# A change to a kernel

A Trainium2 kernel in raw Bass. Each change is traced through the code before it is run; then its result is given, and at the end why.

## The inputs

The reference program's inputs, by name, type and shape:

~~~text
x: float32 [4, 512, 256]
ctx_1024: float32 [4, 1024, 256]
mask_BxSxS2_bf1: bool [4, 512, 1024]
L0_xattn_w_sim: float32 [768]
L0_xattn_b_sim: float32 [1]
L0_xattn_W_qv: float32 [1024, 256]
L0_xattn_b_qv: float32 [256]
L0_ffn_gate_w: float32 [12, 256]
L0_ffn_expert_bias: float32 [12]
L0_ffn_w1: float32 [8, 512, 256]
L0_ffn_w2: float32 [8, 256, 512]
L1_xattn_Wq: float32 [256, 256]
L1_xattn_Wkv: float32 [256, 512]
L1_xattn_Wo: float32 [256, 256]
L1_ffn_Wg: float32 [256, 8]
L1_ffn_alpha: float32 [8]
L1_ffn_ln_w: float32 [8, 256]
L1_ffn_ln_b: float32 [8, 256]
L1_ffn_fc1_w: float32 [8, 256, 1024]
L1_ffn_fc1_b: float32 [8, 1024]
L1_ffn_fc2_w: float32 [8, 1024, 256]
L1_ffn_fc2_b: float32 [8, 256]
~~~

## The kernel

This version passes the check below. Parts that the changes do not touch are left out, as marked.

~~~python
from contextlib import ExitStack
import numpy as np
import concourse.bass as bass
from concourse import mybir
F32 = mybir.dt.float32
BF16 = mybir.dt.bfloat16
F32R = mybir.dt.float32r
I32 = mybir.dt.int32
U8 = mybir.dt.uint8
ALU = mybir.AluOpType
ACT = mybir.ActivationFunctionType
AX = mybir.AxisListType
# ... lines 13 to 17 left out
TB = S // P
# ... lines 19 to 64 left out
def variance(nc, m, dve, stat, cols=slice(0, T), steps=0):
    mean_e, m2_e, mean_o, m2_o = (m.bn[:, cols, k] for k in (1, 2, 4, 5))
    nc.vector.tensor_tensor(m.mean2[:, cols], mean_e, mean_o, ALU.add).then_inc(stat, 1)
    nc.vector.tensor_tensor(m.diff[:, cols], mean_e, mean_o, ALU.subtract).then_inc(stat, 1)
    nc.vector.tensor_tensor(m.m2[:, cols], m2_e, m2_o, ALU.add).then_inc(stat, 1)
    dve.wait_ge(stat, steps + 3)
    nc.vector.tensor_scalar(m.mean[:, cols], m.mean2[:, cols], 0.5, None, ALU.mult).then_inc(stat, 1)
    nc.vector.scalar_tensor_tensor(m.dd[:, cols], m.diff[:, cols], 0.25, m.diff[:, cols], ALU.mult, ALU.mult).then_inc(stat, 1)
    dve.wait_ge(stat, steps + 5)
    nc.vector.scalar_tensor_tensor(m.var[:, cols], m.m2[:, cols], 1.0 / D, m.dd[:, cols], ALU.mult, ALU.add).then_inc(stat, 1)
def inverse_std(nc, m, dve, stat, sqrt_done, cols=slice(0, T), steps=0, roots=1):
    dve.wait_ge(sqrt_done, roots)
    nc.vector.reciprocal(m.rstd[:, cols], m.std[:, cols]).then_inc(stat, 1)
    dve.wait_ge(stat, steps + 7)
def stats_chain(nc, m, dve, stat, sqrt_done, cols=slice(0, T), steps=0, roots=1):
    variance(nc, m, dve, stat, cols, steps)
    inverse_std(nc, m, dve, stat, sqrt_done, cols, steps, roots)
# ... lines 82 to 89 left out
def attention0(nc, m, dram):
    with ExitStack() as ctx:
# ... lines 92 to 133 left out
        names = ("bn_done head_in x_in0 x_in1 wsim_in const_in w_in raw_in00 raw_in01 raw_in10 raw_in11 stat sqrt_done "
# ... lines 135 to 145 left out
        with nc.Block() as block:
# ... lines 147 to 181 left out
            def _(pe):
# ... lines 183 to 217 left out
                def values(b, pair, part):
                    q = b % 2
                    pe.wait_ge(s["pt_lo"], (b * TB + pair * 2 + 2) * 2)
                    if pair == 0 and part == 0:
# ... lines 222 to 226 left out
                    js = range(part * (JC // 2), (part + 1) * (JC // 2))
                    for k in range(KD):
                        ks = slice(k * P, (k + 1) * P)
                        mm = three_passes([(cn_hi[q][:, j, ks], cn_lo[q][:, j, ks], pt_hi[:, j, ts], pt_lo[:, j, ts])
                                           for j in js], av[:, k * S + ts.start:k * S + ts.stop], part == 0, part == 1)
                    if pair and part:
# ... lines 233 to 326 left out
            def _(act):
                def root(cols, steps):
                    act.wait_ge(s["stat"], steps)
                    nc.scalar.activation(m.std[:, cols], m.var[:, cols], ACT.Sqrt,
                                         bias=m.const[:, C_EPS:C_EPS + 1]).then_inc(s["sqrt_done"], 1)
# ... lines 332 to 409 left out
            def _(dve):
# ... lines 411 to 458 left out
                def add_projection(p):
                    dve.wait_ge(s["bias_added"], p + 1)
                    for half in range(2):
                        dve.wait_ge(s["proj_done"], 2 * p + half + 1)
                        xs = m.x[:, p * TB + 2 * half:p * TB + 2 * half + 2, :]
                        nc.vector.tensor_tensor(xs, xs, ex[:, half * 512:(half + 1) * 512].rearrange("p (t d) -> p t d", d=D),
# ... lines 465 to 471 left out
                stats_chain(nc, m, dve, s["stat"], s["sqrt_done"], FIRST, 0, 1)
# ... lines 473 to 482 left out
                stats_chain(nc, m, dve, s["stat"], s["sqrt_done"], REST, 7, 2)
# ... lines 484 to 549 left out
                        norm_enc(b + 2)
                    add_projection(p)
            @block.gpsimd
            def _(pool):
                def split_low(n, hi, lo):
                    for half in range(2):
                        split_low_half(n, hi, lo, half)
                def split_low_half(n, hi, lo, half):
                    pool.wait_ge(s["raw_hi"], n * 2 + half + 1)
                    nc.gpsimd.tensor_tensor(parts_of(lo, half), raw_of(n, half), parts_of(hi, half),
                                            ALU.subtract).then_inc(s["raw_lo"], 1)
                def normal(b, t):
                    g = b * TB + t
                    pool.wait_ge(s["inv_done"], g + 1)
                    apart(m, pool)
                    nc.gpsimd.tensor_scalar(prob[t % 2][:], prob[t % 2][:], rinv[:, g:g + 1], 1.0,
                                            ALU.mult, ALU.mult).then_inc(s["prob_ready"], 1)
                def add_bias(b):
                    pool.wait_ge(s["enc_ready"], b * TB + TB)
                    xs = m.x[:, b * TB:(b + 1) * TB, :]
                    nc.gpsimd.tensor_tensor(xs, xs, bqv[:].unsqueeze(1).broadcast_to([P, TB, D]), ALU.add).then_inc(s["bias_added"], 1)
                nc.gpsimd.memset(zero[:], 0.0).then_inc(s["zero_ready"], 1)
                pool.wait_ge(s["raw_lo"], KD)
                split_low_half(1, cn_hi[0], cn_lo[0], 0)
                normal(0, 0)
                normal(0, 1)
                normal(0, 2)
                pool.wait_ge(s["raw_lo"], 2 * KD)
                split_low_half(2, ct_hi[1], ct_lo[1], 0)
                normal(0, 3)
                pool.wait_ge(s["w_in"], 64)
                add_bias(0)
                for b in range(1, B + 1):
                    p, now, more, q = b - 1, b < B, b < B - 1, b % 2
                    if now:
                        normal(b, 0)
                        if b == 1:
                            pool.wait_ge(s["raw_lo"], 3 * KD)
                        split_low(2 * b + 1, cn_hi[q], cn_lo[q])
                        normal(b, 1)
                        if more:
                            split_low(2 * b + 2, ct_hi[1 - q], ct_lo[1 - q])
                        normal(b, 2)
                    pool.wait_ge(s["hq_a"], p + 1)
                    pool.wait_ge(s["hq_d"], p + 1)
                    nc.gpsimd.tensor_tensor(prod_t[:], enc_t[p % 3][:], hq_t[:], ALU.mult).then_inc(s["prod_ready"], 1)
                    if now:
                        normal(b, 3)
                        add_bias(b)
def attention1(nc, m, dram):
    with ExitStack() as ctx:
        sem = lambda n: nc.alloc_semaphore(name=n)
        sb = lambda n, s, d=F32: ctx.enter_context(nc.sbuf_tensor("c_" + n, s, d))
        ps = lambda n, s: ctx.enter_context(nc.psum_tensor("c_" + n, s, F32))
        xn = m.rows
        xn_hi, xn_lo = (sb(f"xn_{p}", [P, KD, S], F32R) for p in ("hi", "lo"))
        ctx_t = m.stage
        ctx_hi, ctx_lo = (a[:, 0:4, :].rearrange("p (k h) j -> p k (h j)", k=KD) for a in (m.split_hi, m.split_lo))
        wkv_hi, wkv_lo = (a[:, 4:6, :] for a in (m.split_hi, m.split_lo))
        wq_hi, wq_lo = (a[:, 6, :].rearrange("p (k d) -> p k d", k=KD) for a in (m.split_hi, m.split_lo))
        mask = sb("mask", [P, TB, M], U8)
        minf = sb("minf", [P, TB, M], BF16)
        q_hi, q_lo = (sb(f"q_{p}", [P, KD, S], F32R) for p in ("hi", "lo"))
        k_hi, k_lo = (sb(f"k_{p}", [P, KD, M], F32R) for p in ("hi", "lo"))
        v2 = sb("v2", [P, JC, H, 2 * HD], F32R)
        prob = [sb(f"prob{q}", [P, M]) for q in range(4)]
        pt_hi, pt_lo = ([sb(f"pt_{p}{q}", [P, JC, S], F32R) for q in range(2)] for p in ("hi", "lo"))
        att_part = sb("att_part", [P, S])
        att_t = sb("att_t", [P, KD, S])
        att_odd = sb("att_odd", [P, 2 * P])
        wo = sb("wo", [P, KD, D])
        nmax = sb("nmax", [P, 4])
        rsum = sb("rsum", [P, 4])
        rinv = sb("rinv", [P, 4])
        tiles = lambda a: a.rearrange("p (t d) -> p t d", d=D)
        y_of = [(xn[:], tiles(ctx_t[:])), (tiles(prob[0][:]), tiles(prob[1][:])), (tiles(prob[2][:]), tiles(prob[3][:])),
                (tiles(att_t[:].rearrange("p k s -> p (k s)")), xn[:])]
        cols = lambda b, more=1: slice(b * TB, (b + more) * TB)
        sc = [ps(f"sc{q}", [P, M]) for q in range(2)]
        tp = [ps(f"tp{q}", [P, S]) for q in range(2)]
# ... lines 630 to 636 stand in the diff
        UP = 2 * TB
        PIECES = 2 * KD
        def three(a_hi, a_lo, b_hi, b_lo):
            return (a_hi, b_hi), (a_hi, b_lo), (a_lo, b_hi)
        def unit(b, u, side):
            return (b * UP + u) * 2 + side
        def ctx_piece(p):
            half, k = divmod(p, KD)
            return k, slice(half * 512, (half + 1) * 512)
        def ctx_raw(b, p):
            return ctx_t[:, p % 2 * 512:(p % 2 + 1) * 512]
        def heads_out(b, hp, pair):
            if b % 2 and hp == 0 and pair == 0:
                return att_odd[:]
            return att_t[:, hp, pair * 2 * P:(pair + 1) * 2 * P]
        def value_part(n):
            return n // 4, n // 2 % 2, n % 2
        with nc.Block() as block:
            @block.sync
            def _(sp):
                def load_ctx(b, p):
                    k, hs = ctx_piece(p)
                    sp.dma_start(ctx_raw(b, p), dram["ctx_t"][k * P:(k + 1) * P, b * M + hs.start:b * M + hs.stop]
                                 ).then_inc(s[f"ctx_in{p}"], 16)
                def load_mask(b):
                    sp.dma_start(mask[:], dram["mask"][b * S:(b + 1) * S, :]
                                 .rearrange("(t p) j -> p t j", p=P)).then_inc(s["mask_in"], 16)
                def out_rows(b):
                    sp.wait_ge(s["x_ready"], 2 * b + 2)
                    sp.dma_start(dram["out"][b * S:(b + 1) * S, :].rearrange("(t p) d -> p t d", p=P),
                                 m.x[:, b * TB:(b + 1) * TB, :]).then_inc(m.out_ready, 16)
                def load_y(b, k):
                    sp.dma_start(y_of[b][k], dram["ybuf"][k * ROWS + b * S:k * ROWS + (b + 1) * S, :]
                                 .rearrange("(t p) d -> p t d", p=P)).then_inc(s[f"y{b}_in"], 16)
                for k in range(2):
                    load_y(0, k)
                load_mask(0)
                for b in (1, 2):
                    for k in range(2):
                        load_y(b, k)
                load_y(3, 0)
                sp.dma_start(wo[:], dram["Wo"].rearrange("(k p) d -> p k d", p=P)).then_inc(s["wo_in"], 16)
                sp.wait_ge(s["xn_tp"], KD)
                load_y(3, 1)
                sp.wait_ge(s["x_sum"], 2 * TB)
                for b in range(1, B):
                    for p in range(PIECES):
                        if b > 1 or p >= 2:
                            sp.wait_ge(s["ctx_lo"], PIECES * b + p - 1)
                        load_ctx(b, p)
                        if p == 1:
                            sp.wait_ge(s["mfin_ready"], TB * b)
                            load_mask(b)
                            if b == 1:
                                sp.dma_start(m.b1[:], dram["b1"]).then_inc(m.bias_in, 16)
                                sp.dma_start(m.ln_w[:], dram["ln_w"]).then_inc(m.bias_in, 16)
                                sp.dma_start(m.ln_b[:], dram["ln_b"]).then_inc(m.bias_in, 16)
                    if b > 1:
                        out_rows(b - 2)
                out_rows(B - 2)
                sp.dma_start(dram["out"][T * P:(T + 1) * P, :], m.x[:, 0, :]).then_inc(m.out_ready, 16)
                out_rows(B - 1)
            @block.gpsimd
            def _(pool):
                pool.sem_inc(s["minf_ready"], 1)
                pool.sem_inc(s["ctx_lo"], PIECES)
                def ctx_low(b, p):
                    k, hs = ctx_piece(p)
                    pool.wait_ge(s["ctx_hi"], b * PIECES + p + 1)
                    nc.gpsimd.tensor_tensor(ctx_lo[:, k, hs], ctx_raw(b, p), ctx_hi[:, k, hs], ALU.subtract).then_inc(s["ctx_lo"], 1)
                def mask_tile(b, t):
                    if t == 0:
                        pool.wait_ge(s["mask_in"], b * 16 + 16)
                    pool.wait_ge(s["minf_ready"], b * TB + t + 1)
                    apart(m, pool)
                    nc.gpsimd.tensor_scalar(minf[:, t, :], mask[:, t, :], -1.0, BIG, ALU.add, ALU.mult).then_inc(s["mfin_ready"], 1)
                    pool.wait_ge(s["mfin_ready"], b * TB + t + 1)
                    apart(m, pool)
                    nc.gpsimd.tensor_scalar(minf[:, t, :], minf[:, t, :], 10.0, 1.0, ALU.mult, ALU.mult).then_inc(s["minf_ready"], 1)
                def normal(b, u):
                    for side in range(2):
                        n, w = unit(b, u, side), (2 * u + side) % 4
                        pool.wait_ge(s["inv_done"], n + 1)
                        apart(m, pool)
# ... lines 721 to 735 stand in the diff
                mask_tile(0, 1)
                for k in range(2):
                    add_experts(2, k)
                for b in range(B):
                    for u in range(UP):
                        normal(b, u)
                        if b == 0 and u < 2:
                            add_experts(3, u)
                            mask_tile(0, 2 + u)
                        if b < B - 1:
                            if u in (3, 5):
                                ctx_low(b + 1, u - 3)
                                ctx_low(b + 1, u - 2)
                            if u >= TB:
                                mask_tile(b + 1, u - TB)
            @block.tensor
            def _(pe):
                def three_passes(out, parts):
                    pairs = [p for part in parts for p in three(*part)]
                    for n, (lhs, rhs) in enumerate(pairs):
                        mm = nc.tensor.matmul(out, lhs, rhs, start=(n == 0), stop=(n == len(pairs) - 1))
                    return mm
                def turn_x(k, bank):
                    for t in range(TB):
                        mm = nc.tensor.transpose(bank[:, t * P:(t + 1) * P], xn[:, t, k * P:(k + 1) * P], ident)
                    mm.then_inc(s["xn_tp"], 1)
                def k_proj(c, half, bank):
                    cs = slice(c * P, (c + 1) * P)
                    hs = slice(half * 512, (half + 1) * 512)
                    three_passes(bank, [(wkv_hi[:, k, cs], wkv_lo[:, k, cs], ctx_hi[:, k, hs], ctx_lo[:, k, hs])
                                           for k in range(KD)]).then_inc(s["k_done"], 1)
                def q_proj(c, bank):
                    cs = slice(c * P, (c + 1) * P)
                    three_passes(bank, [(wq_hi[:, k, cs], wq_lo[:, k, cs], xn_hi[:, k, :], xn_lo[:, k, :])
                                           for k in range(KD)]).then_inc(s["q_done"], 1)
                def v_proj(c, bank):
                    for j in range(2):
                        js = slice((c * 2 + j) * P, (c * 2 + j + 1) * P)
                        mm = three_passes(bank[:, j * D:(j + 1) * D],
                                          [(ctx_hi[:, k, js], ctx_lo[:, k, js], wkv_hi[:, k, D:2 * D], wkv_lo[:, k, D:2 * D])
                                           for k in range(KD)])
                    mm.then_inc(s["v_done"], 1)
                def scores(b, u):
                    hp, t = divmod(u, TB)
                    ts = slice(t * P, (t + 1) * P)
                    if t == 0:
                        pe.wait_ge(s["k_lo"], (b * KD + hp) * 2 + 2)
                        pe.wait_ge(s["q_lo"], b * KD + hp + 1)
                    if b or u:
                        pe.wait_ge(s["max_done"], unit(b, u, 0))
                    for half in range(2):
                        hs = slice(half * 512, (half + 1) * 512)
                        for n, (qx, kx) in enumerate(three(q_hi, q_lo, k_hi, k_lo)):
                            for side in range(2):
                                rows = slice(side * HD, (side + 1) * HD)
                                mm = nc.tensor.matmul(sc[side][:, hs], qx[rows, hp, ts], kx[rows, hp, hs],
                                                      start=(n == 0), stop=(n == 2))
                    mm.then_inc(s["qk_done"], 1)
                def turn(b, u, side):
                    n = unit(b, u, side)
                    pe.wait_ge(s["prob_ready"], n + 1)
                    for half, done in enumerate(("tp_lo", "tp_hi")):
                        if n:
                            pe.wait_ge(s["pt_lo"], n * 2 - 1 + half)
                        for j in range(JC // 2):
                            at = half * 512 + j * P
                            mm = nc.tensor.transpose(tp[half][:, j * P:(j + 1) * P], prob[(2 * u + side) % 4][:, at:at + P], ident)
                        mm.then_inc(s[done], 1)
                def values(b, n):
                    hp, pair, side = value_part(n)
                    pe.wait_ge(s["pt_lo"], unit(b, hp * TB + pair * 2 + 1, side) * 2 + 2)
                    if b * 8 + n:
                        pe.wait_ge(s["att_ready"], b * 8 + n)
                    ts = slice(pair * 2 * P, (pair + 1) * 2 * P)
                    for part in range(2):
                        for j in range(JC):
                            mm = nc.tensor.matmul(av[:, side * 2 * P:(side + 1) * 2 * P], v2[:, j, hp * 2 + side, :],
                                                  (pt_hi, pt_lo)[part][side][:, j, ts],
                                                  start=(part == 0 and j == 0), stop=(part == 1 and j == JC - 1))
                    mm.then_inc(s["av_done"], 1)
# ... lines 816 to 826 left out
                pe.wait_ge(s["xn_ready"], TB)
# ... lines 828 to 835 left out
                for b in range(B):
# ... lines 837 to 880 left out
                    if before:
                        pe.wait_ge(s["wo_in"], 16)
# ... lines 883 to 891 left out
                    if more:
                        if before:
                            pe.wait_ge(s["x_ready"], b * 2)
                        pe.wait_ge(s["xn_ready"], b * TB + 2 * TB)
# ... lines 896 to 903 left out
                    if more:
                        pe.wait_ge(s["xn_lo"], b * KD + 2 * KD)
                        pe.wait_ge(s["ctx_lo"], b * PIECES + PIECES + 2)
# ... lines 907 to 909 left out
                    if more:
                        pe.wait_ge(s["k_lo"], b * 4 + 5)
                        pe.wait_ge(s["ctx_lo"], b * PIECES + 2 * PIECES)
# ... lines 913 to 932 left out
            def _(act):
                def x_norm(b, t):
                    act.wait_ge(s["stat"], 15)
                    nc.scalar.activation(xn[:, t, :], m.x[:, ds(b * TB + t, 1), :].rearrange("p a d -> p (a d)"), ACT.Identity,
                                         scale=m.rstd[:, ds(b * TB + t, 1)], bias=m.nmr[:, ds(b * TB + t, 1)]).then_inc(s["xn_ready"], 1)
                def ctx_high(b, p):
# ... lines 939 to 941 left out
                    nc.scalar.activation(ctx_hi[:, k, hs], ctx_raw(b, p), ACT.Copy).then_inc(s["ctx_hi"], 1)
                def x_high(b, k, bank):
                    act.wait_ge(s["xn_tp"], b * KD + k + 1)
# ... lines 945 to 979 left out
                def root(b, more, steps):
                    act.wait_ge(s["stat"], steps)
                    nc.scalar.activation(m.std[:, cols(b, more)], m.var[:, cols(b, more)], ACT.Sqrt,
                                         bias=m.const[:, C_EPS:C_EPS + 1]).then_inc(s["sqrt_done"], 1)
                act.sem_inc(s["ctx_hi"], PIECES)
# ... lines 985 to 999 left out
                        k_high(b, 1, 0, xb[:])
                    high_and_exp(b, 0)
                    if before:
                        head_part(b - 1, 5)
                        k_high(b, 1, 1, xb[:])
                        high_parts(b - 1, 7, 1)
                    q_high(b, 1, xb)
                    high_and_exp(b, 1)
                    if before:
                        head_part(b - 1, 6)
                    high_parts(b, 0, 1)
                    if before:
                        head_part(b - 1, 7)
                    if before:
                        v_high(b, 0, xb[:])
                    high_parts(b, 1, 0)
                    exponentials(b, 2, 0)
                    if before:
                        v_high(b, 1, xb[:])
                    exponentials(b, 2, 1)
                    high_parts(b, 1, 1)
                    if before:
                        v_high(b, 2, xb[:])
                        v_high(b, 3, xb[:])
                    high_and_exp(b, 3)
                    head_part(b, 0)
                    high_parts(b, 2, 1)
                    if b == 0:
                        root(1, B - 1, 13)
                    if more:
                        ctx_high(b + 1, 0)
                        ctx_high(b + 1, 1)
                        if b:
                            x_norm(b + 1, 0)
                    high_and_exp(b, 4)
                    head_part(b, 1)
                    high_parts(b, 3, 1)
                    if more:
                        for t in range(1 if b else 0, TB):
                            x_norm(b + 1, t)
                    if more:
                        x_high(b + 1, 0, xb)
                    high_and_exp(b, 5)
                    head_part(b, 2)
                    if more:
                        x_high(b + 1, 1, xb)
                    high_parts(b, 4, 1)
                    if more:
                        ctx_high(b + 1, 2)
                        ctx_high(b + 1, 3)
                    if more:
                        k_high(b + 1, 0, 0, xb[:])
                    high_and_exp(b, 6)
                    head_part(b, 3)
                    if more:
                        k_high(b + 1, 0, 1, xb[:])
                    high_parts(b, 5, 1)
                    if more:
                        q_high(b + 1, 0, xb)
                    high_and_exp(b, 7)
                    head_part(b, 4)
                    high_parts(b, 6, 1)
                high_parts(B - 1, 7, 0)
                head_part(B - 1, 5)
                high_parts(B - 1, 7, 1)
                for n in (6, 7):
                    head_part(B - 1, n)
                nc.scalar.activation(m.spare1[:], m.const[:, C_EPS:C_EPS + 1], ACT.Sqrt)
            @block.vector
            def _(dve):
                def x_low(b, k, bank):
                    dve.wait_ge(s["xn_hi"], b * KD + k + 1)
                    nc.vector.tensor_tensor(xn_lo[:, k, :], bank[:], xn_hi[:, k, :], ALU.subtract).then_inc(s["xn_lo"], 1)
                def add_experts(n):
                    t, k = n % TB, n // TB
                    if n == 0:
                        dve.wait_ge(s["y0_in"], 32)
                    if k:
                        dve.wait_ge(s["x_sum"], n - TB + 1)
                    nc.vector.scalar_tensor_tensor(m.x[:, t, :], y_of[0][k][:, t, :], m.g[:, k, t:t + 1], m.x[:, t, :],
# ... lines 1080 to 1086 stand in the diff
                def k_low(b, c, half, bank):
                    hs = slice(half * 512, (half + 1) * 512)
                    dve.wait_ge(s["k_hi"], (b * KD + c) * 2 + half + 1)
                    nc.vector.tensor_tensor(k_lo[:, c, hs], bank, k_hi[:, c, hs], ALU.subtract).then_inc(s["k_lo"], 1)
                def q_low(b, c, bank):
                    dve.wait_ge(s["q_hi"], b * KD + c + 1)
                    nc.vector.scalar_tensor_tensor(q_lo[:, c, :], bank[:], SCALE, q_hi[:, c, :],
                                                   ALU.mult, ALU.subtract).then_inc(s["q_lo"], 1)
                def v_low(b, c, bank):
                    dve.wait_ge(s["v_hi"], b * 4 + c + 1)
                    js = slice(2 * c, 2 * c + 2)
                    nc.vector.tensor_tensor(v2[:, js, :, HD:2 * HD], bank.rearrange("p (j h d) -> p j h d", h=H, d=HD),
                                            v2[:, js, :, 0:HD], ALU.subtract).then_inc(s["v_lo"], 1)
                def maximum(b, u, side):
                    t, w = u % TB, (2 * u + side) % 4
                    if side == 0:
                        dve.wait_ge(s["qk_done"], b * UP + u + 1)
                        dve.wait_ge(s["minf_ready"], b * TB + t + 2)
                    apart(m, dve)
                    nc.vector.tensor_tensor_reduce(out=prob[w][:], in0=sc[side][:], in1=minf[:, t, :], scale=-1.0,
                                                   scalar=BIG, op0=ALU.add, op1=ALU.min,
                                                   accum_out=nmax[:, w:w + 1]).then_inc(s["max_done"], 1)
                def invert(b, u, side):
                    w = (2 * u + side) % 4
                    dve.wait_ge(s["exp_done"], unit(b, u, side) + 1)
                    nc.vector.reciprocal(rinv[:, w:w + 1], rsum[:, w:w + 1]).then_inc(s["inv_done"], 1)
                def low_parts(b, u, side):
                    t = u % TB
                    for half in range(2):
                        js = slice(half * 4, half * 4 + 4)
                        dve.wait_ge(s["pt_hi"], unit(b, u, side) * 2 + half + 1)
                        nc.vector.tensor_tensor(pt_lo[side][:, js, t * P:(t + 1) * P], tp[half][:].rearrange("p (j i) -> p j i", i=P),
                                                pt_hi[side][:, js, t * P:(t + 1) * P], ALU.subtract).then_inc(s["pt_lo"], 1)
                def head_sum(b, n):
                    hp, pair, side = value_part(n)
                    mine = slice(0, HD) if side == 0 else slice(HD, P)
                    ts = slice(pair * 2 * P, (pair + 1) * 2 * P)
                    dve.wait_ge(s["att_half"], b * 8 + n + 1)
                    nc.vector.tensor_tensor(heads_out(b, hp, pair)[mine, :], av[mine, side * 2 * P:(side + 1) * 2 * P], att_part[mine, ts],
                                            ALU.add).then_inc(s["att_ready"], 1)
                def add_projection(b, half, bank):
                    dve.wait_ge(s["proj_done"], b * 2 + half + 1)
                    xs = m.x[:, ds(b * TB + 2 * half, 2), :]
                    nc.vector.tensor_tensor(xs, xs, bank[:].rearrange("p (t d) -> p t d", d=D),
                                            ALU.add).then_inc(s["x_ready"], 1)
                def new_stats(b):
                    dve.wait_ge(s["x_ready"], b * 2 + 2)
                    batch_stats(nc, m, b)
                def both_maxima(b, u):
                    maximum(b, u, 0)
                    maximum(b, u, 1)
                def low_and_inverse(b, u):
                    if u:
                        low_parts(b, u - 1, 0)
                    elif b:
                        low_parts(b - 1, 7, 0)
                    invert(b, u, 0)
                    invert(b, u, 1)
                def late_scale(b, more, steps, roots):
                    inverse_std(nc, m, dve, s["stat"], s["sqrt_done"], cols(b, more), steps, roots)
                    nc.vector.scalar_tensor_tensor(m.nmr[:, cols(b, more)], m.mean[:, cols(b, more)], -1.0, m.rstd[:, cols(b, more)],
                                                   ALU.mult, ALU.mult).then_inc(s["stat"], 1)
                for n in range(2 * TB):
                    add_experts(n)
                summed(0)
                dve.wait_ge(s["x_bn"], 1)
                stats_chain(nc, m, dve, s["stat"], s["sqrt_done"], cols(0))
                for t in range(TB):
                    normalise(nc, m, xn[:, t, :], t).then_inc(s["xn_ready"], 1)
                k_low(0, 0, 0, xb[:])
                k_low(0, 0, 1, av[:])
                for k in range(KD):
                    x_low(0, k, tp[k])
                k_low(0, 1, 0, sc[0][:, 0:512])
                k_low(0, 1, 1, sc[0][:, 512:1024])
                v_low(0, 0, sc[1][:, 0:512])
                v_low(0, 1, sc[1][:, 512:1024])
                q_low(0, 0, xb)
                v_low(0, 2, av[:])
# ... lines 1166 to 1172 stand in the diff
                    else:
                        v_low(0, 3, tp[0][:])
                    low_and_inverse(b, 0)
                    if before:
                        k_low(b, 1, 1, xb[:])
                        head_sum(b - 1, 5)
                        low_parts(b - 1, 7, 1)
# ... lines 1180 to 1186 stand in the diff
                    if before:
                        head_sum(b - 1, 6)
                    low_parts(b, 0, 1)
                    if before:
                        head_sum(b - 1, 7)
                    if b == 0:
                        summed(2)
                    both_maxima(b, 2)
                    if before:
                        v_low(b, 0, xb[:])
                    low_parts(b, 1, 0)
                    invert(b, 2, 0)
                    if before:
                        v_low(b, 1, xb[:])
                    invert(b, 2, 1)
                    low_parts(b, 1, 1)
                    if before:
                        v_low(b, 2, xb[:])
                    if b == 0:
                        summed(3)
                        dve.wait_ge(s["x_bn"], B)
                        variance(nc, m, dve, s["stat"], cols(1, B - 1), 7)
                    both_maxima(b, 3)
                    if before:
                        v_low(b, 3, xb[:])
                    low_and_inverse(b, 3)
                    head_sum(b, 0)
                    low_parts(b, 2, 1)
                    both_maxima(b, 4)
                    if b == 0:
                        late_scale(1, B - 1, 7, 2)
                    if before:
                        add_projection(b - 1, 0, xb)
                    low_and_inverse(b, 4)
                    if before:
                        add_projection(b - 1, 1, xb)
                    head_sum(b, 1)
                    low_parts(b, 3, 1)
                    both_maxima(b, 5)
                    if more:
                        x_low(b + 1, 0, xb)
                    low_and_inverse(b, 5)
                    if more:
                        x_low(b + 1, 1, xb)
                    head_sum(b, 2)
                    low_parts(b, 4, 1)
                    both_maxima(b, 6)
                    if more:
                        k_low(b + 1, 0, 0, xb[:])
                    low_and_inverse(b, 6)
                    if more:
                        k_low(b + 1, 0, 1, xb[:])
                    head_sum(b, 3)
                    low_parts(b, 5, 1)
                    both_maxima(b, 7)
                    if more:
                        q_low(b + 1, 0, xb)
                    low_and_inverse(b, 7)
                    head_sum(b, 4)
                    low_parts(b, 6, 1)
                    if before:
                        new_stats(b - 1)
                low_parts(B - 1, 7, 0)
                head_sum(B - 1, 5)
                low_parts(B - 1, 7, 1)
                for n in (6, 7):
                    head_sum(B - 1, n)
                add_projection(B - 1, 0, xb)
                add_projection(B - 1, 1, tp[1])
                new_stats(B - 1)
def experts(nc, m, dram, layer):
    first = layer == 0
    ne = 12 if first else E
    F = 512 if first else 1024
    FC = F // P
    FH = FC // 2
    HC = FH * P
    WL = LANES if first else 2
    PAIRS = T // 2
    TPX = 3
# ... lines 1267 to 1271 left out
    with ExitStack() as ctx:
# ... lines 1273 to 1359 left out
        names = ("w_in b2_in stat sqrt_done xn_act xn_dve xn_tp xn_t logit_done logit_ready "
# ... lines 1361 to 1374 left out
        def flat_part(tile, part):
            return tile[:, ds(part, 1), :].rearrange("p a j -> p (a j)")
# ... lines 1377 to 1385 left out
        with nc.Block() as block:
            @block.sync
            def _(sp):
# ... lines 1389 to 1410 left out
                if not first:
                    sp.wait_ge(s["xn_out"], 32)
                    sp.wait_ge(s["xn_tp"], PAIRS)
# ... lines 1414 to 1480 left out
            def _(act):
# ... lines 1482 to 1490 left out
                act.wait_ge(s["stat"], 6)
                nc.scalar.activation(m.std[:], m.var[:], ACT.Sqrt, bias=m.const[:, C_EPS:C_EPS + 1]).then_inc(s["sqrt_done"], 1)
                act.wait_ge(s["stat"], 8)
# ... lines 1494 to 1496 left out
                for i in range(PAIRS):
                    act.wait_ge(s["xn_tp"], i + 1)
# ... lines 1499 to 1517 left out
                def step(n, j, turn):
# ... lines 1519 to 1537 left out
                    if first:
                        part = split_part(n, j, turn)
                        if part is not None:
                            act.wait_ge(s["raw_in"], 48)
                            nc.scalar.activation(flat_part(m.split_hi, part), flat_part(raw, part), ACT.Copy).then_inc(s["split_hi"], 1)
# ... lines 1543 to 1546 left out
            def _(pe):
# ... lines 1548 to 1550 left out
                def turn_pair(i):
# ... lines 1552 to 1561 left out
                    mm.then_inc(s["xn_tp"], 1)
# ... lines 1563 to 1656 left out
            def _(dve):
# ... lines 1658 to 1662 left out
                stats_chain(nc, m, dve, s["stat"], s["sqrt_done"])
                V.scalar_tensor_tensor(m.nmr[:], m.mean[:], -1.0, m.rstd[:], ALU.mult, ALU.mult).then_inc(s["stat"], 1)
# ... lines 1665 to 1818 left out
                def step(n, j, turn):
# ... lines 1820 to 1824 left out
                    if first:
                        part = split_part(n, j, turn)
                        if part is not None:
                            dve.wait_ge(s["split_hi"], part + 1)
                            V.tensor_tensor(flat_part(m.split_lo, part), flat_part(raw, part), flat_part(m.split_hi, part),
# ... lines 1830 to 1913 left out
~~~

## The check

Each version is built for the chip and then run in the instruction-level simulator with its race detector on. The run must end, and the outputs must be finite and agree with the reference within bounds. A version can fail by a data race, a semaphore race, a deadlock, NaN or inf, wrong values, a read of memory that it has not written, or a refusal by the build. The simulator fills memory that was never written with NaN and refuses most reads of bytes that still belong to an earlier tile.

## Change 1, to the kernel above

~~~diff
--- before.py
+++ after.py
@@ -630,7 +630,7 @@
         xb = ps("xb", [P, S])
         av = ps("av", [P, S])
         ident = m.const[:, C_IDENT:C_IDENT + P]
-        names = ("wo_in y0_in y1_in y2_in y3_in x_sum sum_p x_bn stat sqrt_done ctx_in0 ctx_in1 ctx_in2 ctx_in3 mask_in mfin_ready minf_ready ctx_hi ctx_lo xn_ready xn_tp "
+        names = ("wo_in y0_in y1_in y2_in y3_in x_sum sum_p sum_d x_bn stat sqrt_done ctx_in0 ctx_in1 ctx_in2 ctx_in3 mask_in mfin_ready minf_ready ctx_hi ctx_lo xn_ready xn_tp "
                  "xn_hi xn_lo q_done q_hi q_lo k_done k_hi k_lo v_done v_hi v_lo qk_done max_done exp_done inv_done prob_ready "
                  "tp_lo tp_hi pt_hi pt_lo av_done att_half att_ready proj_done x_ready").split()
         s = {n: sem("c_" + n) for n in names}
@@ -721,15 +721,16 @@
                         nc.gpsimd.tensor_scalar(prob[w][:], prob[w][:], rinv[:, w:w + 1], 1.0,
                                                 ALU.mult, ALU.mult).then_inc(s["prob_ready"], 1)
                 def add_experts(b, k):
-                    part = ((b - 1) * 2 + k) * (TB + 1)
+                    part = (b - 1) * 2 + k
                     pool.wait_ge(s[f"y{b}_in"], 32)
                     apart(m, pool)
                     for t in range(TB):
                         nc.gpsimd.tensor_scalar(y_of[b][k][:, t, :], y_of[b][k][:, t, :], m.g[:, k, b * TB + t:b * TB + t + 1],
                                                 1.0, ALU.mult, ALU.mult).then_inc(s["sum_p"], 1)
-                    pool.wait_ge(s["sum_p"], part + TB)
-                    xs = m.x[:, b * TB:(b + 1) * TB, :]
-                    nc.gpsimd.tensor_tensor(xs, xs, y_of[b][k], ALU.add).then_inc(s["sum_p"], 1)
+                    pool.wait_ge(s["sum_p"], (part + 1) * TB)
+                    if k:
+                        pool.wait_ge(s["sum_d"], part * 16)
+                    nc.gpsimd.dma_start(m.x[:, b * TB:(b + 1) * TB, :], y_of[b][k], accum_op=ALU.add).then_inc(s["sum_d"], 16)
                 mask_tile(0, 0)
                 for k in range(2):
                     add_experts(1, k)
@@ -1080,7 +1081,7 @@
                                                    ALU.mult, ALU.add).then_inc(s["x_sum"], 1)
                 def summed(b):
                     if b:
-                        dve.wait_ge(s["sum_p"], b * 2 * (TB + 1))
+                        dve.wait_ge(s["sum_d"], b * 32)
                     else:
                         dve.wait_ge(s["x_sum"], 2 * TB)
                     batch_stats(nc, m, b).then_inc(s["x_bn"], 1)
@@ -1166,7 +1167,7 @@
                 for b in range(B):
                     before, more = b > 0, b < B - 1
                     if b == 0:
-                        dve.wait_ge(s["sum_p"], 2 * (TB + 1))
+                        dve.wait_ge(s["sum_d"], 32)
                     both_maxima(b, 0)
                     if before:
                         k_low(b, 1, 0, xb[:])
@@ -1180,7 +1181,7 @@
                     else:
                         summed(1)
                     if b == 0:
-                        dve.wait_ge(s["sum_p"], 4 * (TB + 1))
+                        dve.wait_ge(s["sum_d"], 64)
                     both_maxima(b, 1)
                     q_low(b, 1, xb)
                     low_and_inverse(b, 1)
~~~

### Trace

1. The hunks, in order.
 - Names: adds semaphore `sum_d` to `attention1`.
 - Pool `add_experts(b, k)`: `part` becomes `(b - 1) * 2 + k`. The scale loop still increments `sum_p`, four per call. The `sum_p` target changes, and a `sum_d` wait is added when `k` is 1. The Pool add into `m.x` becomes a Pool-queue DMA with `accum_op=ALU.add`, which adds 16 to `sum_d`.
 - `summed(b)`: waits on `sum_d` at `b * 32` instead of `sum_p`.
 - DVE, b == 0, before `both_maxima(0, 0)`: waits for `sum_d` 32.
 - DVE, b == 0, before `both_maxima(0, 1)`: waits for `sum_d` 64.

2. Names. `s = {n: sem("c_" + n) for n in names}` allocates `c_sum_d`, so every `s["sum_d"]` resolves. The printed increments of it are those of the six DMAs: b = 1, 2, 3 with k = 0, 1, hence 96 in all.

3. `sum_p` arithmetic. Each call now gives TB = 4 increments. For (1,0), part = 0 and the wait is 4; for (1,1), part = 1 and it is 8; for (2,0) it is 12; for (3,1), part = 5 and it is 24. Each equals the total issued so far, so each wait needs every scale of the call to have finished. The scaled `y_of[b][k]` is therefore complete before its DMA is issued. No waiter with the old (TB + 1) count remains among the printed lines: the three DVE waits all moved to `sum_d`. This part closes.

4. Operand legality of the DMA. Destination `m.x[:, b * TB:(b + 1) * TB, :]` is SBUF, 128 partitions by 4 by 256. The source is the same shape: `tiles(prob[0][:])` splits 1024 columns into 4 by 256, and `xn[:]` and the `att_t` view have the four tiles that the scale loop indexes. The Trainium skill's DMA page allows accumulation only on descriptors generated by GpSimd, and the issuer is `nc.gpsimd`. The destination names each element once. `prob` and `att_t` are declared F32; the declarations of `m.x` and `xn` are left out, so a dtype cast cannot be excluded from them, but GpSimd may cast too. No refusal is visible.

5. Two accumulates on the same bytes. The DMAs (b,0) and (b,1) both read and rewrite batch b of `m.x`. Can an update be lost? For k = 1 the line `pool.wait_ge(s["sum_d"], part * 16)` asks for 16, 48 and 80. When it is reached, exactly `part` DMAs have been issued, with a total of `part * 16`. Only full completion of all of them meets it. The pair is ordered; different b touch different rows.

6. DMAs in flight together. For k = 0 there is no `sum_d` wait. The Pool order is `mask_tile(0, 0)`, DMA 0 (b=1,k=0), DMA 1 (b=1,k=1), `mask_tile(0, 1)`, DMA 2 (b=2,k=0), DMA 3 (b=2,k=1). Is DMA 2 held until DMA 1 has landed? Between them come waits on `minf_ready` 2, `mfin_ready` 2, `y2_in` 32 and `sum_p` 12. `minf_ready` reaches 2 from the initial `sem_inc` and `mask_tile(0, 0)`; `mfin_ready` 2 follows from the two mask instructions; `y2_in` comes from the sync loads, issued with no wait before them; `sum_p` comes from the scales. None needs DMA 1's completion. `apart` lies in omitted lines, so nothing is assumed of it. Thus DMA 1 and DMA 2 may both be in flight on one semaphore.

7. DVE's wait for 32. The line before `both_maxima(0, 0)` is `dve.wait_ge(s["sum_d"], 32)`, meant to say that DMAs 0 and 1 have landed. DMA 1 was issued after DMA 0's 16, so the count starts at 16 there. With DMA 2 also issued, 32 can be met by DMA 1's sixteen, by DMA 2's sixteen, or by a mixture such as 9 of DMA 1 and 7 of DMA 2. Does queue order rescue it? The Trainium skill's DMA page says the sixteen engines finish independently and that a wait on a shared semaphore can pass early because a later DMA's engine completions fill the count; it asks for one semaphore per in-flight slot. Being on one Pool queue therefore does not rescue this wait.

8. Can DVE be at that wait early enough for this? DVE reaches it after the layer's opening work on batch 0, which the Pool sequence above does not wait for beyond its own loads. DMA 2 can be issued before or after DVE arrives: nothing makes DMA 2 wait for DVE's pass of 32, since the first Pool wait tied to `both_maxima` is `inv_done` in `normal(0, 0)`, after DMA 3. So the ambiguity exists in the ordering itself, not only in timing.

9. What is behind the early pass. `maximum(0, 0, 1)` writes `prob[1]`, and `y_of[1][1]` is `tiles(prob[1][:])`, which DMA 1 may still be reading. Soon afterwards `summed(1)` waits for the same 32 and `batch_stats` reads batch 1 of `m.x`, which DMA 1 may still be writing. These are data hazards that follow from the same unsound wait.

10. The wait for 64. `add_experts(3, 0)` follows `normal(0, 0)` and issues DMA 4 with no `sum_d` wait. `normal(0, 0)` needs `inv_done` 2, from `low_and_inverse(0, 0)`, which comes before DVE's wait for 64. So DMA 4 can overlap DMA 3, and 64 can be met by DMA 4's increments in DMA 3's place. `both_maxima(0, 1)` then overwrites `prob[3]`, DMA 3's source. A second instance of the same fault.

11. DMA 5 and the wait for 96. DMA 5 waits for 80, which needs DMAs 0 to 4 in full. `summed(3)` waits for 96, the total of all six, so that wait is sound. The `att_t` written later by `head_sum(0, 0)` and the `xn` rewritten by `x_norm` behind `stat` 15 both come after it. These close.

12. Deadlock check. Pool's k = 1 waits depend only on its own earlier DMAs. DVE's 32 and 64 need DMAs 0 to 3, all issued before Pool's first wait on DVE's maxima. `summed(2)` asks for 64, already issued. `summed(3)` asks for 96, which needs DMA 5, issued after `normal(0, 1)`; that waits on `inv_done` from u = 1, before `summed(3)` in DVE order. No cycle appears.

13. Weighing. Counts, operands and liveness hold. The fault met first is the wait for 32 on `sum_d`, which increments of DMA 2 can meet in place of DMA 1's. It is a fault of ordering on every schedule, whereas the overwritten `prob[1]` and the early `m.x` read are its consequences. A detector checking which increments can satisfy a wait should report that first; a data race on `prob[1]` is the next likeliest report. The forecast is a semaphore race.

Verdict before the run: it fails with a semaphore race (chance of passing: 10 in 100).

### Result

The version failed with a semaphore race.

~~~text
SemaphoreRace: DVE (I-8235) waits for semaphore $111 c_sum_d >= 32, which can be met by Pool (I-5038) (incremented it to 16), Pool (I-5047) (incremented it to 32) and also by Pool (I-5038) (incremented it to 16), Pool (I-5061) (incremented it to 48): on hardware the wait may pass after either.
~~~

## Trying a fix

Step 7 found this. The Pool instructions are DMA 0 (I-5038), DMA 1 (I-5047) and DMA 2 (I-5061); DVE I-8235 waits for `c_sum_d` 32. One semaphore per batch separates them, and also the 64 case of step 10, while `k` 1 still follows `k` 0.

~~~diff
--- before.py
+++ after.py
@@ -631,5 +631,5 @@
         av = ps("av", [P, S])
         ident = m.const[:, C_IDENT:C_IDENT + P]
-        names = ("wo_in y0_in y1_in y2_in y3_in x_sum sum_p sum_d x_bn stat sqrt_done ctx_in0 ctx_in1 ctx_in2 ctx_in3 mask_in mfin_ready minf_ready ctx_hi ctx_lo xn_ready xn_tp "
+        names = ("wo_in y0_in y1_in y2_in y3_in x_sum sum_p sum_d1 sum_d2 sum_d3 x_bn stat sqrt_done ctx_in0 ctx_in1 ctx_in2 ctx_in3 mask_in mfin_ready minf_ready ctx_hi ctx_lo xn_ready xn_tp "
                  "xn_hi xn_lo q_done q_hi q_lo k_done k_hi k_lo v_done v_hi v_lo qk_done max_done exp_done inv_done prob_ready "
                  "tp_lo tp_hi pt_hi pt_lo av_done att_half att_ready proj_done x_ready").split()
@@ -730,6 +730,6 @@
                     pool.wait_ge(s["sum_p"], (part + 1) * TB)
                     if k:
-                        pool.wait_ge(s["sum_d"], part * 16)
-                    nc.gpsimd.dma_start(m.x[:, b * TB:(b + 1) * TB, :], y_of[b][k], accum_op=ALU.add).then_inc(s["sum_d"], 16)
+                        pool.wait_ge(s[f"sum_d{b}"], 16)
+                    nc.gpsimd.dma_start(m.x[:, b * TB:(b + 1) * TB, :], y_of[b][k], accum_op=ALU.add).then_inc(s[f"sum_d{b}"], 16)
                 mask_tile(0, 0)
                 for k in range(2):
@@ -1082,5 +1082,5 @@
                 def summed(b):
                     if b:
-                        dve.wait_ge(s["sum_d"], b * 32)
+                        dve.wait_ge(s[f"sum_d{b}"], 32)
                     else:
                         dve.wait_ge(s["x_sum"], 2 * TB)
@@ -1168,5 +1168,5 @@
                     before, more = b > 0, b < B - 1
                     if b == 0:
-                        dve.wait_ge(s["sum_d"], 32)
+                        dve.wait_ge(s["sum_d1"], 32)
                     both_maxima(b, 0)
                     if before:
@@ -1182,5 +1182,5 @@
                         summed(1)
                     if b == 0:
-                        dve.wait_ge(s["sum_d"], 64)
+                        dve.wait_ge(s["sum_d2"], 32)
                     both_maxima(b, 1)
                     q_low(b, 1, xb)
~~~

Each of `sum_d1`, `sum_d2` and `sum_d3` receives 16 twice, and its second DMA is issued only after 16 was reached, so 16 and 32 have one meaning each. Buffers of batches 1 and 2 are reused behind their own 32, those of batch 3 behind `summed(3)`. No cycle is added. Two more semaphores are allocated. The remaining risk is a hidden fault in left-out lines or in the dtypes of `m.x` and `xn`; it looks small. Chance of passing: 87 in 100.

The patched version passed the check.

The run confirms that with `sum_d1`, `sum_d2` and `sum_d3` the check reports nothing, and the forecast held; the patched version was not run on a chip. The patch cures the fault and gives up nothing of the change: (2,0) may still fly beside (1,1), at the price of two more semaphores. The 64 case of step 10 is mended by the same lines, though no run tested that hunk alone. No further printed place needs mending.

## Why change 1 failed

The rule rests on the Trainium skill's DMA page: engines finish independently, so when DMAs are in flight together on one semaphore, a wait for less than their total can be filled by a later one's completions; the page's cure is one semaphore per in-flight slot. Before the change the adds were Pool compute instructions, each counted by 1 on `sum_p` in Pool's in-order queue, so a count stood for one point in that queue.

A chip can be harmed, by the DMA page's account (not run): after an early pass `maximum(0, 0, 1)` may overwrite `prob[1]`, the source of (1,1), and `batch_stats` may read batch 1 of `m.x` too early.

The trace in hindsight. The forecast was right. Steps 6 and 7 decided it, and they hold.

The result settles that the build accepts the DMA, step 4's doubt, and that the wait for 32 is reported first. The second instance in step 10, at 64, is not in the message; the patched version lacks it, since `sum_d2` reaches 32 only through (2,0) and (2,1). Step 6 leaves the omitted `apart` unassumed, and the reported race agrees with its finding that nothing holds (2,0) back until (1,1) has landed.

To carry over. When engine adds on an in-order queue become DMAs counted on one semaphore, check for each intermediate threshold whether a later DMA can be issued before the earlier one has landed; if so, give each group its own semaphore, or order the later DMA after the wait or after the landing of the DMAs that the wait counts.
